# A change to a kernel

A Trainium2 kernel in raw Bass. Each change is traced through the code before it is run; then its result is given, and at the end why.

## The inputs

From the reference program:

~~~python
kernel_name = 'mk_xattn_ffn_d2_seqx_r4_3a98b7'
~~~

The reference program's inputs, by name, type and shape:

~~~text
x: float32 [4, 512, 512]
ctx_2048: float32 [4, 512, 512]
mask_BxS2_bk0: bool [4, 512]
L0_ffn_gate_w: float32 [1408, 512]
L0_ffn_up_w: float32 [1408, 512]
L0_ffn_down_w: float32 [512, 1408]
L0_ffn_gate_s: float32 [1408]
L0_ffn_up_s: float32 [1408]
L0_ffn_down_s: float32 [512]
L1_ffn_w_gate: float32 [2048, 512]
L1_ffn_w_up: float32 [2048, 512]
L1_ffn_w_down: float32 [512, 2048]
~~~

## The kernel

This version passes the check below. Parts that the changes do not touch are left out, as marked.

~~~python
import concourse.bass as bass
from concourse import mybir
from contextlib import ExitStack
T, D, B, S2 = 2048, 512, 4, 512
I0, I1 = 1408, 2048
P = 128
NT = T // P
TPB = NT // B
KD = D // P
C0, C1 = I0 // P, I1 // P
PAIRS = NT // 2
FP8_MAX, ACT_FLOOR, W_FLOOR = 448.0, 1e-4, 1e-6
# ... lines 13 to 21 left out
def fused_blocks(nc, x, ctx_t, ctx_n, mask, gate_t, up_t, down_t, gate_s, up_s, down_s,
                 wg_t, wu_t, wd_t, had512, had128, eye, half, out):
    fp32, bf16, fp16 = mybir.dt.float32, mybir.dt.bfloat16, mybir.dt.float16
# ... lines 25 to 27 left out
    AX = mybir.AxisListType
    RMAX, RADD = bass.bass_isa.ReduceOp.max, bass.bass_isa.ReduceOp.add
    with ExitStack() as ctx:
        def sb(name, shape, dt=fp32):
            return ctx.enter_context(nc.sbuf_tensor(name, shape, dt))
        def sem(name):
            return ctx.enter_context(nc.semaphore(name))
        X = sb("X", [P, NT, D])
        H512 = sb("H512", [P, KD, D], fp16)
        H128 = sb("H128", [P, P])
        I32 = sb("I32", [P, P])
        I16 = sb("I16", [P, P], fp16)
        mhalf = sb("mhalf", [P, 1])
        bn, mv, carrier, ve, rstd = {}, {}, {}, {}, {}
        for r in ("a", "b"):
            bn[r], mv[r], carrier[r] = sb("bn_" + r, [P, 2, 6]), sb("mv_" + r, [P, 2, 2]), sb("carrier_" + r, [P, 2])
            ve[r], rstd[r] = sb("ve_" + r, [P, 2, 1]), sb("rstd_" + r, [P, 2, 1])
        room = {"a": "a", "b": "b", "c": "a", "d": "b"}
        gs = sb("gs", [P, C0])
        us = sb("us", [P, C0])
        ds_bc = sb("ds_bc", [P, D])
        one_bf = sb("one_bf", [1, P], bf16)
        ones = sb("ones", [16, P])
        one_f = ones[0:1, :]
# ... lines 52 to 58 stand in the diff
        thr = sb("thr", [P, 3])
        nthr = sb("nthr", [P, 3])
        cmx = sb("cmx", [P, B, 16])
        cmx_top = sb("cmx_top", [16, B])
        cmx_diag = sb("cmx_diag", [16, B, 16])
        cinv = sb("cinv", [P, B, 16])
        csd = sb("csd", [P, B, 16])
        KB = 256
        arena = sb("arena", [P, 161 * KB])
        def cut(kb, words, dt=fp32):
            a = arena[:, int(kb * KB):int(kb * KB) + words]
            return a if dt == fp32 else a.bitcast(dt)
        gW = cut(0, 2816, fp16).rearrange("p (k i) -> p k i", k=KD)
        uW = cut(11, 2816, fp16).rearrange("p (k i) -> p k i", k=KD)
        dW = cut(22, 2816, fp16).rearrange("p (c n) -> p c n", c=C0)
# ... lines 74 to 89 stand in the diff
        xlT = cut(60, 1024, fp16).rearrange("p (k m) -> p k m", k=KD)
        b_xn = [cut(64 + 2 * t, 512) for t in range(4)]
        b_sil = [cut(72 + 2 * u, 256) for u in range(2)]
# ... lines 93 to 100 left out
        ctxs = cut(96, 16384).rearrange("p (e t k m) -> p e t k m", e=B, t=2, k=KD)
# ... lines 102 to 111 left out
        yrh = yr.bitcast(fp16).rearrange("p (c m t) -> p c m t", m=P, t=2)
# ... lines 113 to 116 left out
        d_xh = cut(20, 256, fp16).rearrange("p (k m) -> p k m", k=KD)
        d_xl = cut(21, 256, fp16).rearrange("p (k m) -> p k m", k=KD)
        d_r = cut(22, 512)
        drh = d_r.bitcast(fp16).rearrange("p (k m t) -> p k m t", m=P, t=2)
# ... lines 121 to 126 stand in the diff
        ps = ctx.enter_context(nc.psum_tensor("ps", [P, 8, 512], fp32))
        def bank(i):
            return ps[:, i, :]
        def bank4(i):
            return ps[:, i, :].rearrange("p (k m) -> p k m", k=4)
        x_in = [sem(f"x_in{e}") for e in range(B)]
        x0_in = [sem("x_in_tile0"), sem("x_in_tile1")]
        cT0_in = [sem(f"cT_in0_{b}") for b in range(KD)]
        cT_in, const_in, row_in, had_in = [sem(f"cT_in{e}") for e in range(B)], sem("const_in"), sem("row_in"), sem("had_in")
        c_round, c_pround = sem("c_round"), sem("c_pool_round")
        gu_in, dn_in = sem("gate_up_in"), sem("down_in")
        w1a_in = [sem("w1a_in0"), sem("w1a_in1")]
# ... lines 139 to 154 stand in the diff
        c_xn_r, c_tp, c_xT_r, c_sc, c_neg, c_p_r, c_ptp, c_pT_r, c_ro, c_norm, c_add = (
            sem("c_" + n) for n in ("xn_ready", "transposed", "xT_ready", "scores", "neg_max", "probs", "probs_transposed", "pT_ready", "readout", "norm", "added"))
        d_xn_r, d_tp, d_xh_r, d_xl_r, d_f, d_fsm, d_fr, d_qtp, d_qT_r, d_gu, d_sil_r, d_h_r = (
            sem("d_" + n) for n in ("xn_ready", "transposed", "xh_ready", "xl_ready", "fwht", "front_smalls", "front_rounded", "q_transposed", "qT_ready", "gate_up", "silu", "hidden"))
        d_bf0, d_bfp, d_bfl = sem("d_butterfly_first"), sem("d_butterfly_pool"), sem("d_butterfly_last_tile")
        d_htp, d_hT_r, d_y, d_Y_r, d_ysm, d_yr, d_yqtp, d_yqT_r, d_dn, d_add = (
            sem("d_" + n) for n in ("h_transposed", "hT_ready", "y_product", "Y_ready", "y_smalls", "y_rounded", "yq_transposed", "yqT_ready", "down", "added"))
        out_done = sem("out_done")
        x_v = x.rearrange("(t p) d -> p t d", p=P)
        out_v = out.rearrange("(t p) d -> p t d", p=P)
        def tile_of(t, j):
            return t[:, bass.ds(j, 1), :].rearrange("p a d -> p (a d)")
        def wait(eng, s, v):
            if not isinstance(v, int) or v > 0:
                eng.wait_ge(s, v)
        def tiles(eng, body, lead, lag, start=None, stop=None):
            first = lag + 2 + lag % 2
            end = NT - lead - (NT - lead) % 2
            for k in range(-lead if start is None else start, first):
                body(k, k % 2)
            with eng.Fori(first // 2, end // 2) as pair:
                for u in range(2):
                    body(2 * pair + u, u)
            for k in range(end, NT + lag if stop is None else stop):
                body(k, k % 2)
        def blocks(t, e):
# ... lines 181 to 186 stand in the diff
            return n % 2 + (0 if at(j, NT - 2) or at(j, NT - 1) else 6)
        def yq_bank(j, n):
            return n + (2 if at(j, NT - 3) or at(j, NT - 2) or at(j, NT - 1) else 6)
# ... lines 190 to 198 left out
        w1_src = [w.rearrange("(k p) i -> p k i", p=P) for w in (wg_t, wu_t)] + [wd_t.rearrange("(c p) n -> p c n", p=P)]
        def w1_chunk(n):
            if n < 8:
                return w1_src[n // 4][:, n % 4, :]
            return w1_src[2][:, 4 * (n - 8):4 * (n - 8) + 4, :]
        @block.sync
# ... lines 205 to 211 stand in the diff
            sp.dma_start(X[:, 0, :], x_v[:, 0, :]).then_inc(x0_in[0], 16)
            for dst, src in ((mhalf[:, :], half), (I32[:, :], eye)):
                sp.dma_start(dst, src).then_inc(const_in, 16)
            sp.dma_start(X[:, 1, :], x_v[:, 1, :]).then_inc(x0_in[1], 16)
            sp.dma_start(ctxT[:, 0, 3, :], ctx_t[0][3 * P:4 * P, :]).then_inc(cT0_in[3], 16)
            sp.dma_start(X[:, 2:4, :], x_v[:, 2:4, :]).then_inc(x_in[0], 16)
            for dst, src in ((gs[:, :], gate_s), (us[:, :], up_s), (ds_row[:, :], down_s), (cut(156, 512).bitcast(i32)[0:1, :], mask)):
                sp.dma_start(dst, src).then_inc(row_in, 16)
            sp.wait_ge(gu_in, 32)
            ctx_load(1)
            x_load(1)
            for dst, src in ((H128[:, :], had128), (H512[:, :, :], had512.rearrange("(k p) m -> p k m", p=P))):
                sp.dma_start(dst, src).then_inc(had_in, 16)
# ... lines 225 to 250 stand in the diff
                    sp.wait_ge(w1_done, n - 1)
                sp.dma_start(w1raw[n % 2], w1_chunk(n)).then_inc(w1_in[n % 2], 16)
            for j in range(NT):
                sp.wait_ge(d_add, j + 1)
                sp.dma_start(out_v[:, j, :], X[:, j, :]).then_inc(out_done, 16)
            sp.wait_ge(out_done, 16 * NT)
        @block.gpsimd
        def _(pool):
            def root(g, j, u):
                r = room[g]
                pool.wait_ge(st_step[g], 4 * j + 4)
# ... lines 262 to 278 stand in the diff
            for dst, src, done in ((gW, gate_t.rearrange("(k p) i -> p k i", p=P), gu_in),
                                   (uW, up_t.rearrange("(k p) i -> p k i", p=P), gu_in),
                                   (dW, down_t.rearrange("(c p) n -> p c n", p=P), dn_in)):
# ... lines 282 to 284 left out
            root("a", 2, 0)
            root("b", 0, 0)
            root("b", 1, 1)
# ... lines 288 to 296 stand in the diff
                    root("a", n0 + 2, 0)
                if g % 2 == 0 and e < B:
# ... lines 299 to 306 stand in the diff
            def first_tile_subtract(s):
                if s == 0:
                    pool.wait_ge(d_bf0, 2)
# ... lines 310 to 313 left out
                nc.gpsimd.tensor_tensor(b[:, :, 1, :], a[:, :, 0, :], a[:, :, 1, :], ALU.subtract).then_inc(d_bfp, 1)
            def pool_stages(j, u):
                pool.wait_ge(d_bf0, 2 * j + 2)
                for s, (src, dst) in enumerate(((HB, HA[u]), (HA[u], HD), (HD, HC[u]))):
# ... lines 318 to 324 left out
                    nc.gpsimd.tensor_tensor(b[:, :, 0, :], a[:, :, 0, :], a[:, :, 1, :], ALU.add).then_inc(d_bfp, 1)
                    nc.gpsimd.tensor_tensor(b[:, :, 1, :], a[:, :, 0, :], a[:, :, 1, :], ALU.subtract).then_inc(d_bfp, 1)
            def d_body(k, u):
# ... lines 328 to 334 left out
                elif on(k - 1):
                    pool_stages(k - 1, 1 - u)
            tiles(pool, d_body, 2, 1, stop=NT)
        def half_bank(i):
            return ps[:, i, :].bitcast(fp16).rearrange("p (c m) -> p c m", c=8)
        qT_bank = ps[:, 4, 0:256].bitcast(fp16).rearrange("p (k m) -> p k m", k=KD)
        @block.scalar
        def _(act):
# ... lines 343 to 362 stand in the diff
                wait(act, a_round, 4 * j - 4)
# ... lines 364 to 387 stand in the diff
                wait(act, b_gu, C0 * (j // 2 - 1))
                nc.scalar.activation(xhT[:, :, at:at + P], bank4(2 + j % 2), ACT.Copy).then_inc(b_xh_r, 1)
            def b_silu(g, c):
# ... lines 391 to 393 left out
                nc.scalar.activation(b_sil[n % 2], bank(n % 2)[:, 0:2 * P], ACT.Silu, scale=gs[:, c:c + 1]).then_inc(b_sil_r, 1)
            def b_high(g, c):
# ... lines 396 to 398 left out
                    wait(act, b_dn, 2 * g - 2)
                nc.scalar.activation(hh[:, c, at:at + 2 * P], b_h[n % 2], ACT.Copy).then_inc(b_hh_r, 1)
            def b_group(g):
# ... lines 402 to 438 stand in the diff
            context_scaled(0, 1)
            a_scale(0)
# ... lines 441 to 456 stand in the diff
            act.wait_ge(row_in, 64)
            for g in range(PAIRS):
                b_group(g)
            def c_body(k, u):
                w = 1 - u
                if on(k + 1):
                    act.wait_ge(c_tp, k + 2)
                    wait(act, c_sc, k)
                    nc.scalar.activation(c_xT[w], bank4(w), ACT.Copy).then_inc(c_xT_r, 1)
                if on(k - 1):
                    act.wait_ge(c_ptp, k)
                    wait(act, c_ro, k - 2)
                    nc.scalar.activation(c_pT[w], bank4(4 + w), ACT.Copy).then_inc(c_pT_r, 1)
                if at(k, NT - 2):
                    d_high(0)
                if on(k):
# ... lines 473 to 475 left out
                    nc.scalar.activation(c_p[u], bank(2 + u), ACT.Exp, bias=c_sm[:, u, 1:2], scale=SM_SCALE,
                                         accum_out=c_sm[:, u, 2:3]).then_inc(c_p_r, 1)
# ... lines 478 to 481 left out
            def d_high(j):
                act.wait_ge(d_tp, j + 1)
                wait(act, d_f, j)
                nc.scalar.activation(d_xh, bank4(front_bank(j, 0)), ACT.Copy).then_inc(d_xh_r, 1)
            def d_round(j, w):
                act.wait_ge(d_fsm, 6 * j + 6)
                wait(act, d_qtp, j)
                nc.scalar.activation(d_r, bank(front_bank(j, 1)), ACT.Copy, bias=ROUND_HALF,
                                     scale=f_sm[:, w, 3:4]).then_inc(d_fr, 1)
            def d_turned(j, w):
                act.wait_ge(d_qtp, j + 1)
                wait(act, d_gu, 4 * j - 4)
                nc.scalar.activation(d_qT[w], qT_bank, ACT.Copy, bias=-HALF_OFFSET).then_inc(d_qT_r, 1)
            tiles(act, c_body, 1, 1)
            def d_silu(k, u, n):
# ... lines 497 to 499 left out
                nc.scalar.activation(d_sil[n % 2], bank(2 * (n % 2)), ACT.Silu, scale=f_sm[:, u, 4:5]).then_inc(d_sil_r, 1)
            def y_round(j, u, i):
# ... lines 502 to 504 left out
                nc.scalar.activation(yr[:, 1024 * i:1024 * i + 1024], Y[:, 1024 * i:1024 * i + 1024], ACT.Copy,
                                     bias=ROUND_HALF, scale=y_sm[:, u, 7:8]).then_inc(d_yr, 1)
# ... lines 507 to 601 left out
        def _(dve):
            V = nc.vector
            def stats(g, j, u):
# ... lines 605 to 607 left out
                V.bn_stats(bn[r][:, u, :], tile_of(X, j)).then_inc(s, 1)
# ... lines 609 to 612 left out
                V.tensor_scalar(ve[r][:, u, :], mv[r][:, u, 1:2], LN_EPS, None, ALU.add).then_inc(s, 1)
            def norm(g, j, u, dst, ready):
                r = room[g]
                dve.wait_ge(st_rstd[g], j + 1)
                V.tensor_scalar(dst, tile_of(X, j), mv[r][:, u, 0:1], rstd[r][:, u, :], ALU.subtract, ALU.mult).then_inc(ready, 1)
            def first_context_max(b):
                dve.wait_ge(cT0_in[b], 16)
                V.tensor_reduce(cmx[:, 0, 4 * b:4 * b + 4], ctxT[:, 0, b, :].rearrange("p (n m) -> p n m", m=P), AX.X, ALU.max,
                                apply_absolute_value=True).then_inc(c_amax0, 1)
            def context_max(e):
                dve.wait_ge(cT_in[e], 16)
# ... lines 624 to 649 stand in the diff
                else:
                    dve.wait_ge(x_in[j // 4], 16)
                stats("a", j, j % 2)
# ... lines 653 to 659 stand in the diff
                dve.wait_ge(a_xn_r, j + 1)
                V.tensor_reduce(a, a_xn[u].rearrange("p (b m) -> p b m", m=P), AX.X, ALU.max,
                                apply_absolute_value=True).then_inc(a_smalls, 1)
                dve.wait_ge(a_smalls, n + 1)
                V.tensor_scalar(back, a, ACT_FLOOR, 1.0 / FP8_MAX, ALU.max, ALU.mult).then_inc(a_smalls, 1)
                dve.wait_ge(a_smalls, n + 2)
                V.reciprocal(to8, back).then_inc(a_smalls, 1)
            def a_rounding(j):
                u, n = j % 2, 4 * j
                dve.wait_ge(a_v_r, 4 * j + 4)
                wait(dve, a_round, n)
                V.tensor_scalar(a_pow.bitcast(i32), a_v[u].bitcast(i32), EXPONENT, None, ALU.bitwise_and).then_inc(a_round, 1)
                dve.wait_ge(a_round, n + 1)
                V.tensor_scalar(a_grid, a_pow, E4M3_LEAST, ROUND_E4M3, ALU.max, ALU.mult).then_inc(a_round, 1)
# ... lines 674 to 684 stand in the diff
            def b_norm(j):
                wait(dve, b_tp, j - 3)
                norm("b", j, j % 2, b_xn[j % 4], b_xn_r)
            def b_low(j):
                at = j % 4 * P
                dve.wait_ge(b_xh_r, j + 1)
                V.tensor_tensor(xlT[:, :, at:at + P], bank4(2 + j % 2), xhT[:, :, at:at + P], ALU.subtract).then_inc(b_xl_r, 1)
            V.memset(ones[:, :], 1.0).then_inc(ones_r, 1)
            V.memset(one_bf[:, :], 1.0).then_inc(ones_r, 1)
            a_stats(0)
            a_stats(1)
# ... lines 696 to 698 left out
            V.tensor_copy(I16[:, :], I32[:, :]).then_inc(eye16, 1)
            context_top(0)
# ... lines 701 to 705 left out
            context_rounding(0, 0, 0)
            a_rounding(0)
            context_grid(0, 2)
            context_rounding(0, 2, 2)
# ... lines 710 to 719 stand in the diff
            b_low(0)
            b_norm(1)
            b_low(1)
            def mask_rows():
                dve.wait_ge(row_in, 64)
# ... lines 725 to 731 stand in the diff
                dve.wait_ge(prep, 3)
                V.tensor_scalar(thr[:, :], wscale[:, :], 0.5, None, ALU.mult).then_inc(prep, 1)
                V.tensor_scalar(nthr[:, :], wscale[:, :], -0.5, None, ALU.mult).then_inc(prep, 1)
            def b_hidden(g, c):
# ... lines 736 to 738 left out
                V.scalar_tensor_tensor(b_h[n % 2], bank(n % 2)[:, 2 * P:4 * P], us[:, c:c + 1], b_sil[n % 2],
                                       ALU.mult, ALU.mult).then_inc(b_h_r, 1)
            def h_low(g, c):
# ... lines 742 to 745 left out
                V.tensor_tensor(hl[:, c, at:at + 2 * P], b_h[n % 2], hh[:, c, at:at + 2 * P], ALU.subtract).then_inc(b_hl_r, 1)
            def round_weights(n, u, i):
# ... lines 748 to 751 left out
                V.scalar_tensor_tensor(W1[:, bass.ds(n, 1), :].rearrange("p a w -> p (a w)"), w1raw[u], thr[:, bass.ds(i, 1)],
                                       b_mark[u], ALU.is_gt, ALU.subtract).then_inc(w1_done, 1)
            def b_down(j):
# ... lines 755 to 757 left out
                V.tensor_tensor(b_tmp[t % 2], bank(6 + t % 2), ds_bc[:, :], ALU.mult).then_inc(b_scaled, 1)
                dve.wait_ge(b_scaled, j + 1)
                V.tensor_tensor(tile_of(X, j), tile_of(X, j), b_tmp[t % 2], ALU.add).then_inc(b_add, 1)
            def b_group(g):
                n0, n1, more = 2 * g + 2, 2 * g + 3, g + 1 < PAIRS
                e = g // 2 + 1
                ahead = g % 2 == 0 and e < B
                for c in range(C0):
                    if c == 0 and g:
                        b_down(2 * g - 1)
                    b_hidden(g, c)
                    if c >= 1:
                        h_low(g, c - 1)
# ... lines 771 to 799 stand in the diff
                    a_residual(n1)
                    b_stats(n1)
                    if n0 + 2 < NT:
                        a_stats(n0 + 2)
                    b_norm(n1)
                    if n0 + 2 < NT:
                        a_norm(n0 + 2)
                    if g == 0:
                        dve.wait_ge(ds_r, 1)
                    b_low(n0)
                    b_down(2 * g)
                    b_low(n1)
                    if ahead:
# ... lines 813 to 816 left out
            def c_body(k, u):
# ... lines 818 to 822 left out
                if on(k - 1):
# ... lines 824 to 828 left out
                    V.tensor_tensor(c_sm[:, w, 4:5], c_sm[:, w, 3:4], valid[:, bass.ds(e, 1)], ALU.mult).then_inc(c_norm, 1)
# ... lines 830 to 838 left out
                if on(k):
                    dve.wait_ge(c_sc, k + 1)
                    wait(dve, c_p_r, k - 1)
                    V.tensor_reduce(c_sm[:, u, 0:1], bank(2 + u), AX.X, ALU.max, negate=True).then_inc(c_neg, 1)
                    dve.wait_ge(c_neg, 2 * k + 1)
                    V.tensor_scalar(c_sm[:, u, 1:2], c_sm[:, u, 0:1], SM_SCALE, None, ALU.mult).then_inc(c_neg, 1)
# ... lines 845 to 1005 left out
        def _(pe):
            M = nc.tensor.matmul
            def transposes(dst, src, eye_sb, done):
                for b in range(KD):
# ... lines 1010 to 1041 stand in the diff
                wait(pe, b_h_r, n - 1)
                for i, W in enumerate((gW, uW)):
                    for b in range(KD):
                        for part in (xhT, xlT):
                            last = M(bank(n % 2)[:, 2 * P * i:2 * P * i + 2 * P], W[:, b, c * P:c * P + P], part[:, b, at:at + 2 * P],
                                     start=(b == 0 and part is xhT), stop=(b == KD - 1 and part is xlT))
                last.then_inc(b_gu, 1)
# ... lines 1049 to 1054 stand in the diff
                    for part in (hh, hl):
                        last = M(bank(6 + j % 2), part[:, c, at:at + P], dW[:, c, :],
                                 start=(c == 0 and part is hh), stop=(c == C0 - 1 and part is hl))
                last.then_inc(b_dn, 1)
            def b_group(g):
                n0, n1, more = 2 * g + 2, 2 * g + 3, g + 1 < PAIRS
                e = g // 2 + 1
                ahead = g % 2 == 0 and e < B
                pe.wait_ge(b_xl_r, 2 * g + 2)
# ... lines 1064 to 1080 stand in the diff
                        M(bank(2)[:, 0:B], one_f, vrow[:, :], start=True, stop=True).then_inc(valid_ps, 1)
                if g == 0:
                    pe.wait_ge(dn_in, 16)
                    pe.wait_ge(ds_r, 1)
                b_down(2 * g)
                if more:
                    b_turn(n0)
                    b_turn(n1)
# ... lines 1089 to 1091 left out
            def c_body(k, u):
# ... lines 1093 to 1101 left out
                if on(k):
# ... lines 1103 to 1107 left out
                    for b in range(KD):
                        last = M(bank(2 + u), c_xT[u][:, b, :],
                                 ctxs[:, bass.ds(B - 1 - e, 1), 0, b, :].rearrange("p a m -> p (a m)"), start=False, stop=(b == KD - 1))
                    last.then_inc(c_sc, 1)
# ... lines 1112 to 1119 left out
                if on(k - 1):
# ... lines 1121 to 1123 left out
                    for b in range(KD):
                        last = M(bank(6 + w), c_pT[w][:, b, :],
                                 ctxs[:, bass.ds(B - 1 - e, 1), 1, b, :].rearrange("p a m -> p (a m)"), start=(b == 0), stop=(b == KD - 1))
                    last.then_inc(c_ro, 1)
# ... lines 1128 to 1131 left out
            def d_front(j):
# ... lines 1133 to 1136 left out
                for b in range(KD):
                    for part in (d_xh, d_xl):
                        last = M(bank(front_bank(j, 1)), part[:, b, :], H512[:, b, :],
                                 start=(b == 0 and part is d_xh), stop=(b == KD - 1 and part is d_xl))
                last.then_inc(d_f, 1)
            def q_turn(j):
                pe.wait_ge(d_fr, j + 1)
                for b in range(KD):
                    last = nc.tensor.transpose(qT_bank[:, b, :], drh[:, b, :, 0], I16[:, :])
                last.then_inc(d_qtp, 1)
            def gate_up(k, u, n):
# ... lines 1148 to 1150 left out
                for i, W in enumerate((Wg, Wu)):
                    for b in range(KD):
                        last = M(bank(2 * (n % 2) + i), d_qT[u][:, b, :], W[:, b, D * n:D * n + D],
# ... lines 1154 to 1192 left out
            def h_last_bits(j, n):
# ... lines 1194 to 1201 left out
                for b in range(4):
                    last = M(bank(y_bank(j, n))[:, b * P:b * P + P], hT[:, 4 * n + b, :], H128[:, :], start=True, stop=True)
                last.then_inc(d_y, 1)
            def yq_turn(j):
# ... lines 1206 to 1209 left out
                for n in range(2):
                    pe.wait_ge(d_yr, 2 * j + n + 1 if not at(j, NT - 1) else 2 * j + 2 * n + 2)
                    for b in range(8):
                        last = nc.tensor.transpose(half_bank(yq_bank(j, n))[:, b, :], yrh[:, 8 * n + b, :, 0], I16[:, :])
                    last.then_inc(d_yqtp, 1)
            def down(j):
                if at(j, NT - 2) or at(j, NT - 1):
                    pe.wait_ge(d_add, j - 1)
                for c in range(C1):
                    if c % 8 == 0:
                        pe.wait_ge(d_yqT_r, 2 * j + c // 8 + 1)
                    last = M(bank(down_bank(j)), yqT[:, c, :], Wd[:, c, :], start=(c == 0), stop=(c == C1 - 1))
# ... lines 1222 to 1327 left out
~~~

## The check

Each version is built for the chip and then run in the instruction-level simulator with its race detector on. The run must end, and the outputs must be finite and agree with the reference within bounds. A version can fail by a data race, a semaphore race, a deadlock, NaN or inf, wrong values, a read of memory that it has not written, or a refusal by the build. The simulator fills memory that was never written with NaN and refuses most reads of bytes that still belong to an earlier tile.

## Change 1, to the kernel above

~~~diff
--- before.py
+++ after.py
@@ -52,7 +52,7 @@
         mbias = sb("mbias", [1, B * S2], bf16)
         vrow = sb("vrow", [1, B])
         valid = sb("valid", [P, B])
-        wabs = sb("wabs", [P, 3, NT])
+        wabs = sb("wabs", [P, 3, 8])
         wsum = sb("wsum", [P, 3])
         wtot = sb("wtot", [P, 3])
         wscale = sb("wscale", [P, 3])
@@ -74,16 +74,17 @@
         mrow = cut(156, 512).bitcast(u8)[0:1, :]
         ds_row = cut(158, 512)[0:1, :]
         ctxT = cut(96, 4096).rearrange("p (e k m) -> p e k m", e=2, k=KD)
-        wdq = cut(112, 4096).rearrange("p (e k m) -> p e k m", e=2, k=KD)
+        wq = cut(112, 2048, fp16).rearrange("p (e k m) -> p e k m", e=2, k=KD)
+        ctxv = cut(120, 2048).rearrange("p (k m) -> p k m", k=KD)
         a_xn = [cut(128 + 2 * u, 512) for u in range(2)]
         a_v = [cut(132 + 2 * u, 512) for u in range(2)]
         a_pow = cut(136, 512)
         a_grid = cut(138, 512)
         a_t = cut(140, 512)
-        a_q = [cut(142 + 2 * u, 512) for u in range(2)]
-        a_xdq = [cut(146 + 2 * u, 512) for u in range(2)]
-        a_xT = [cut(150 + 2 * u, 512).rearrange("p (k m) -> p k m", k=KD) for u in range(2)]
-        w1a = [cut(84 + 6 * u, 1536).rearrange("p (w m) -> p w m", w=3) for u in range(2)]
+        a_q = [cut(142 + u, 256, fp16) for u in range(2)]
+        a_r = cut(144, 2048).rearrange("p (k m) -> p k m", k=KD)
+        a_xT = [cut(152 + u, 256, fp16).rearrange("p (k m) -> p k m", k=KD) for u in range(2)]
+        w1a = [cut(84 + 4 * u, 1024).rearrange("p (a m) -> p a m", a=2) for u in range(2)]
         hh = cut(34, 2816, fp16).rearrange("p (c m) -> p c m", c=C0)
         hl = cut(45, 2816, fp16).rearrange("p (c m) -> p c m", c=C0)
         xhT = cut(56, 1024, fp16).rearrange("p (k m) -> p k m", k=KD)
@@ -121,6 +122,7 @@
         d_qT = [cut(24 + u, 256, bf16).rearrange("p (k m) -> p k m", k=KD) for u in range(2)]
         d_sil = [cut(26 + 2 * u, 512) for u in range(2)]
         a_sm = sb("a_sm", [P, 2, 3, KD])
+        a_coef = sb("a_coef", [P, 2, 16])
         c_sm = sb("c_sm", [P, 2, 6])
         f_sm = sb("f_sm", [P, 2, 8])
         y_sm = sb("y_sm", [P, 2, 12])
@@ -139,16 +141,16 @@
         w1a_done = sem("w1a_done")
         w1_in = [sem("w1_in0"), sem("w1_in1")]
         w1_mark, w1_done = sem("w1_mark"), sem("w1_done")
-        prep, ones_r, mask_r, wdq_r, eye16 = (
-            sem(n) for n in ("prep", "ones_ready", "mask_ready", "wdq_ready", "eye16"))
+        prep, ones_r, mask_r, eye16 = (
+            sem(n) for n in ("prep", "ones_ready", "mask_ready", "eye16"))
         ds_ps, ds_r, valid_ps, valid_r = sem("ds_ps"), sem("ds_ready"), sem("valid_ps"), sem("valid_ready")
         c_amax0, c_amax, c_turned, c_top, c_all, c_small, c_scaled, c_grid = (
             sem("c_" + n) for n in ("amax0", "amax", "max_turned", "max_top", "all", "small", "scaled", "grid"))
         st_step, st_rstd = {}, {}
         for g in "abcd":
             st_step[g], st_rstd[g] = sem(g + "_stat"), sem(g + "_rstd")
-        a_xn_r, a_smalls, a_v_r, a_round, a_xdq_r, a_tp, a_xT_r, a_mm, a_add = (
-            sem("a_" + n) for n in ("xn_ready", "smalls", "v_ready", "rounding", "xdq_ready", "transposed", "xT_ready", "product", "added"))
+        a_xn_r, a_smalls, a_v_r, a_round, a_coef_r, a_tp, a_xT_r, a_mm, a_sc, a_two, a_sum, a_add = (
+            sem("a_" + n) for n in ("xn_ready", "smalls", "v_ready", "rounding", "coef_ready", "transposed", "xT_ready", "product", "scaled", "two_scaled", "summed", "added"))
         b_xn_r, b_tp, b_xh_r, b_xl_r, b_gu, b_sil_r, b_h_r, b_hh_r, b_hl_r, b_dn, b_scaled, b_add = (
             sem("b_" + n) for n in ("xn_ready", "transposed", "xh_ready", "xl_ready", "gate_up", "silu", "hidden", "hid_hi", "hid_lo", "down", "scaled", "added"))
         ctx2_in = sem("ctx2_in")
@@ -181,6 +183,22 @@
             return t[:, e, :, :].rearrange("p k (n m) -> p (k n) m", m=P)
         def spread(t, e):
             return t[:, e, :].unsqueeze(2).to_broadcast([P, 16, P])
+        def on_act(j):
+            return 2 if j < 2 else 4
+        def scaled(j):
+            return 4 * max(j - 2, 0) + 2 * min(j, 2)
+        def a_bank(j, b):
+            return (((2, 3, 5, 6), (0, 1, 7, 5))[j] if j < 2 else ((2, 3, 5, 7), (6, 2, 3, 5))[j % 2])[b]
+        def context_ready(eng, e, b):
+            if e == 0:
+                s, v = (c_pround, 2) if b == 1 else (c_round, 2 * b + 2 if b == 0 else 2 * b)
+            else:
+                s, v = (c_pround, 4 * e + 2 * b) if b < 2 else (c_round, 4 * e + 2 * b)
+            eng.wait_ge(s, v)
+        def context_used(eng, e):
+            eng.wait_ge(c_pround, 4 * e + 2)
+            eng.wait_ge(c_round, 4 * e + 6)
+        turn_half = ps[:, 4, 0:256].bitcast(fp16).rearrange("p (k m) -> p k m", k=KD)
         def at(k, n):
             return isinstance(k, int) and k == n
         def turn_bank(j, n):
@@ -205,7 +223,7 @@
         def _(sp):
             def ctx_load(e):
                 if e >= 2:
-                    sp.wait_ge(wdq_r, KD * (e - 1))
+                    context_used(sp, e - 2)
                 sp.dma_start(ctxT[:, e % 2, :, :], ctx_t[e].rearrange("(k p) m -> p k m", p=P)).then_inc(cT_in[e], 16)
             def x_load(e):
                 sp.dma_start(X[:, TPB * e:TPB * e + TPB, :], x_v[:, TPB * e:TPB * e + TPB, :]).then_inc(x_in[e], 16)
@@ -225,26 +243,29 @@
             x_load(2)
             x_load(3)
             def w1a_load(k):
+                i, m = k // 8, k % 8
                 if k >= 2:
-                    sp.wait_ge(w1a_done, 3 * (k - 1))
-                for i in range(2):
-                    sp.dma_start(w1a[k % 2][:, i, :], w1_src[i][:, k // 4, D * (k % 4):D * (k % 4) + D]).then_inc(w1a_in[k % 2], 16)
-                sp.dma_start(w1a[k % 2][:, 2, :], w1_src[2][:, k, :]).then_inc(w1a_in[k % 2], 16)
-            for k in range(NT):
+                    sp.wait_ge(w1a_done, k - 1)
+                part = w1_src[2][:, 2 * m:2 * m + 2, :] if i == 2 else (
+                    w1_src[i][:, m // 2, 1024 * (m % 2):1024 * (m % 2) + 1024].rearrange("p (a n) -> p a n", a=2))
+                sp.dma_start(w1a[k % 2], part).then_inc(w1a_in[k % 2], 16)
+            for k in range(18):
                 if k == 2:
                     ctx_load(2)
-                elif k == 8:
+                elif k == 9:
                     ctx_load(3)
                 w1a_load(k)
             sp.wait_ge(mask_r, 2)
             sp.wait_ge(ds_ps, 1)
             sp.wait_ge(a_add, NT)
             for e in range(B):
+                for k in range(18 + 2 * e, min(20 + 2 * e, 24)):
+                    w1a_load(k)
                 if e:
                     sp.wait_ge(ctx2_in, 32 * e)
                 for t, src in enumerate((ctx_t, ctx_n)):
                     sp.dma_start(ctxs[:, B - 1 - e, t, :, :], src[e].rearrange("(k p) m -> p k m", p=P)).then_inc(ctx2_in, 16)
-            sp.wait_ge(w1a_done, 3 * NT)
+            sp.wait_ge(w1a_done, 24)
             sp.wait_ge(b_add, NT)
             for n in range(12):
                 if n >= 2:
@@ -262,17 +283,10 @@
                 nc.gpsimd.tensor_tensor(rstd[r][:, u, :], ve[r][:, u, :], mhalf[:, :], ALU.pow).then_inc(st_rstd[g], 1)
             def context_add(e, b):
                 pool.wait_ge(c_grid, 8 * e + (8 if e else 2 * b + 2))
-                nc.gpsimd.tensor_tensor(wdq[:, e % 2, b, :], wdq[:, e % 2, b, :], ctxT[:, e % 2, b, :], ALU.add).then_inc(c_pround, 1)
+                nc.gpsimd.tensor_tensor(ctxv[:, b, :], ctxv[:, b, :], ctxT[:, e % 2, b, :], ALU.add).then_inc(c_pround, 1)
             def context_subtract(e, b, n):
                 pool.wait_ge(c_pround, n)
-                nc.gpsimd.tensor_tensor(wdq[:, e % 2, b, :], wdq[:, e % 2, b, :], ctxT[:, e % 2, b, :], ALU.subtract).then_inc(c_pround, 1)
-            def context_back(e, b):
-                if b < 2:
-                    pool.wait_ge(c_pround, 4 * e + 2 * b)
-                else:
-                    pool.wait_ge(c_round, 4 * e + 2 * b)
-                part = wdq[:, e % 2, b, :].rearrange("p (n m) -> p n m", m=P)
-                nc.gpsimd.tensor_tensor(part, part, spread(csd, e)[:, 4 * b:4 * b + 4, :], ALU.mult).then_inc(wdq_r, 1)
+                nc.gpsimd.tensor_tensor(wq[:, e % 2, b, :], ctxv[:, b, :], ctxT[:, e % 2, b, :], ALU.subtract).then_inc(c_pround, 1)
             pool.wait_ge(const_in, 32)
             root("a", 0, 0)
             root("a", 1, 1)
@@ -288,9 +302,6 @@
             for g in range(PAIRS - 1):
                 n0, n1, e = 2 * g + 2, 2 * g + 3, g // 2 + 1
                 root("a", n1, 1)
-                if g % 2 == 1 and e < B:
-                    context_back(e, 2)
-                    context_back(e, 3)
                 root("b", n0, 0)
                 root("b", n1, 1)
                 if n0 + 2 < NT:
@@ -299,8 +310,6 @@
                     for b in range(2):
                         context_add(e, b)
                         context_subtract(e, b, 4 * e - 1 + 2 * b)
-                    context_back(e, 0)
-                    context_back(e, 1)
             pool.wait_ge(prep, 1)
             nc.gpsimd.partition_all_reduce(wtot[:, :], wsum[:, :], P, RADD).then_inc(prep, 1)
             tiles(pool, lambda k, u: on(k) and root("c", k, u), 0, 0)
@@ -343,20 +352,12 @@
             def context_scaled(e, b):
                 act.wait_ge(c_small, 2 * e + 2)
                 if b == 0:
-                    wait(act, a_mm, 4 * e - 4)
+                    if e:
+                        context_used(act, e - 1)
                 for n in range(4):
-                    last = nc.scalar.activation(wdq[:, e % 2, b, n * P:n * P + P], ctxT[:, e % 2, b, n * P:n * P + P], ACT.Copy,
+                    last = nc.scalar.activation(ctxv[:, b, n * P:n * P + P], ctxT[:, e % 2, b, n * P:n * P + P], ACT.Copy,
                                                 scale=cinv[:, e, 4 * b + n:4 * b + n + 1])
                 last.then_inc(c_scaled, 1)
-            def first_context_back(b):
-                if b == 1:
-                    act.wait_ge(c_pround, 2)
-                else:
-                    act.wait_ge(c_round, 2 * b + 2 if b == 0 else 2 * b)
-                for n in range(4):
-                    last = nc.scalar.activation(wdq[:, 0, b, n * P:n * P + P], wdq[:, 0, b, n * P:n * P + P], ACT.Copy,
-                                                scale=csd[:, 0, 4 * b + n:4 * b + n + 1])
-                last.then_inc(wdq_r, 1)
             def a_scale(j):
                 u = j % 2
                 act.wait_ge(a_smalls, 3 * j + 3)
@@ -364,24 +365,21 @@
                 for b in range(KD):
                     nc.scalar.activation(a_v[u][:, b * P:b * P + P], a_xn[u][:, b * P:b * P + P], ACT.Copy,
                                          scale=a_sm[:, u, 2, b:b + 1]).then_inc(a_v_r, 1)
-            def a_back(j):
-                u = j % 2
-                act.wait_ge(a_round, 4 * j + 4)
-                wait(act, a_tp, j - 1)
-                for b in range(KD):
-                    nc.scalar.activation(a_xdq[u][:, b * P:b * P + P], a_q[u][:, b * P:b * P + P], ACT.Copy,
-                                         scale=a_sm[:, u, 1, b:b + 1]).then_inc(a_xdq_r, 1)
             def a_evac(j):
                 act.wait_ge(a_tp, j + 1)
-                wait(act, a_mm, j - 1)
-                nc.scalar.activation(a_xT[j % 2], bank4(4), ACT.Copy).then_inc(a_xT_r, 1)
+                wait(act, a_mm, 4 * j - 4)
+                nc.scalar.activation(a_xT[j % 2], turn_half, ACT.Copy).then_inc(a_xT_r, 1)
+            def a_scaled_back(j, b):
+                act.wait_ge(a_mm, 4 * j + b + 1)
+                act.wait_ge(a_coef_r, j + 1)
+                wait(act, a_add, j)
+                for n in range(4):
+                    last = nc.scalar.activation(a_r[:, b, n * P:n * P + P], bank(a_bank(j, b))[:, n * P:n * P + P], ACT.Copy,
+                                                scale=a_coef[:, j % 2, 4 * b + n:4 * b + n + 1])
+                last.then_inc(a_sc, 1)
             def weight_sums(k):
-                if k >= NT:
-                    return
-                act.wait_ge(w1a_in[k % 2], 48 * (k // 2) + 48)
-                for i in range(3):
-                    nc.scalar.activation(w1a[k % 2][:, i, :], w1a[k % 2][:, i, :], ACT.Abs,
-                                         accum_out=wabs[:, i, k:k + 1]).then_inc(w1a_done, 1)
+                act.wait_ge(w1a_in[k % 2], 16 * (k // 2) + 16)
+                nc.scalar.activation(w1a[k % 2], w1a[k % 2], ACT.Abs, accum_out=wabs[:, k // 8, k % 8:k % 8 + 1]).then_inc(w1a_done, 1)
             def b_evac(j):
                 at = j % 4 * P
                 act.wait_ge(b_tp, j + 1)
@@ -402,37 +400,44 @@
                 n0, n1, more = 2 * g + 2, 2 * g + 3, g + 1 < PAIRS
                 e = g // 2 + 1
                 ahead = g % 2 == 0 and e < B
-                sums = (0, 0, 3, 5, 8, 10, 13, 16)
                 for c in range(C0):
                     b_silu(g, c)
                     if c >= 1:
                         b_high(g, c - 1)
                     if more:
-                        if c == 2:
-                            a_back(n0)
-                        if c == 4:
+                        if c == 3:
                             a_evac(n0)
                             a_scale(n1)
                         if c == 7:
-                            a_back(n1)
-                        if c == 8:
                             a_evac(n1)
-                        if c in (0, 6, 9):
-                            k = sums[g] + (0, 6, 9).index(c)
-                            if k < sums[g + 1]:
-                                weight_sums(k)
-                    elif c == 6:
-                        act.wait_ge(valid_ps, 1)
-                        nc.scalar.activation(valid[:, :], bank(2)[:, 0:B], ACT.Copy).then_inc(valid_r, 1)
+                        if 4 <= c <= 6:
+                            a_scaled_back(n0, c - 4)
+                        if c == 7:
+                            a_scaled_back(n0, 3)
+                        if c >= 8:
+                            a_scaled_back(n1, c - 8)
+                    else:
+                        if c == 6:
+                            act.wait_ge(valid_ps, 1)
+                            nc.scalar.activation(valid[:, :], bank(2)[:, 0:B], ACT.Copy).then_inc(valid_r, 1)
+                        if 1 <= c <= 6:
+                            weight_sums(17 + c)
                 b_high(g, C0 - 1)
                 if more:
+                    a_scaled_back(n1, 3)
                     if ahead:
                         for b in range(KD):
                             context_scaled(e, b)
                     if n0 + 2 < NT:
                         a_scale(n0 + 2)
+                    if not ahead:
+                        for k in range(3 * g - 3, 3 * g):
+                            weight_sums(k)
                     b_evac(n0)
                     b_evac(n1)
+                    if ahead and g:
+                        for k in range(3 * g - 3, 3 * g):
+                            weight_sums(k)
             for b in range(KD - 1):
                 act.dma_start(ctxT[:, 0, b, :], ctx_t[0][b * P:b * P + P, :]).then_inc(cT0_in[b], 16)
             context_scaled(0, 0)
@@ -441,16 +446,14 @@
             context_scaled(0, 2)
             context_scaled(0, 3)
             a_scale(1)
-            first_context_back(0)
-            a_back(0)
-            first_context_back(1)
             a_evac(0)
-            first_context_back(2)
-            a_back(1)
-            first_context_back(3)
             act.wait_ge(ds_ps, 1)
             nc.scalar.activation(ds_bc[:, :], bank(7), ACT.Copy).then_inc(ds_r, 1)
             a_evac(1)
+            a_scaled_back(0, 2)
+            a_scaled_back(0, 3)
+            a_scaled_back(1, 2)
+            a_scaled_back(1, 3)
             a_scale(2)
             b_evac(0)
             b_evac(1)
@@ -624,26 +627,26 @@
                 V.tensor_reduce(cmx[:, e, :], blocks(ctxT, e % 2), AX.X, ALU.max, apply_absolute_value=True).then_inc(c_amax, 1)
             def context_top(e):
                 dve.wait_ge(c_turned, e + 1)
-                V.tensor_reduce(cmx_top[:, e:e + 1], ps[0:16, 2, 0:P], AX.X, ALU.max).then_inc(c_top, 1)
+                V.tensor_reduce(cmx_top[:, e:e + 1], ps[0:16, 4, 2 * P:3 * P], AX.X, ALU.max).then_inc(c_top, 1)
                 dve.wait_ge(c_top, 2 * e + 1)
                 V.tensor_scalar(cmx_diag[:, e, :], I32[0:16, 0:16], cmx_top[:, e:e + 1], None, ALU.mult).then_inc(c_top, 1)
             def context_scales(e):
                 dve.wait_ge(c_all, e + 1)
-                V.tensor_scalar(csd[:, e, :], ps[:, 2, 256:272], W_FLOOR, 1.0 / FP8_MAX, ALU.max, ALU.mult).then_inc(c_small, 1)
+                V.tensor_scalar(csd[:, e, :], ps[:, 4, 384:400], W_FLOOR, 1.0 / FP8_MAX, ALU.max, ALU.mult).then_inc(c_small, 1)
                 dve.wait_ge(c_small, 2 * e + 1)
                 V.reciprocal(cinv[:, e, :], csd[:, e, :]).then_inc(c_small, 1)
             def context_grid(e, b):
-                w, grid = wdq[:, e % 2, b, :], ctxT[:, e % 2, b, :]
+                w, grid = ctxv[:, b, :], ctxT[:, e % 2, b, :]
                 dve.wait_ge(c_scaled, 4 * e + b + 1)
                 V.tensor_scalar(grid.bitcast(i32), w.bitcast(i32), EXPONENT, None, ALU.bitwise_and).then_inc(c_grid, 1)
                 dve.wait_ge(c_grid, 8 * e + 2 * b + 1)
                 V.tensor_scalar(grid, grid, E4M3_LEAST, ROUND_E4M3, ALU.max, ALU.mult).then_inc(c_grid, 1)
             def context_rounding(e, b, n):
-                w, grid = wdq[:, e % 2, b, :], ctxT[:, e % 2, b, :]
+                w, grid = ctxv[:, b, :], ctxT[:, e % 2, b, :]
                 dve.wait_ge(c_grid, 8 * e + 2 * b + 2)
                 V.tensor_tensor(w, w, grid, ALU.add).then_inc(c_round, 1)
                 dve.wait_ge(c_round, n + 1)
-                V.tensor_tensor(w, w, grid, ALU.subtract).then_inc(c_round, 1)
+                V.tensor_tensor(wq[:, e % 2, b, :], w, grid, ALU.subtract).then_inc(c_round, 1)
             def a_stats(j):
                 if j < 2:
                     dve.wait_ge(x0_in[j], 16)
@@ -653,7 +656,6 @@
             def a_norm(j):
                 u = j % 2
                 wait(dve, a_v_r, 4 * j - 4)
-                wait(dve, a_xdq_r, 4 * j - 4)
                 norm("a", j, u, a_xn[u], a_xn_r)
                 n = 3 * j
                 a, back, to8 = (a_sm[:, u, i, :] for i in range(3))
@@ -674,11 +676,30 @@
                 dve.wait_ge(a_round, n + 2)
                 V.tensor_tensor(a_t, a_v[u], a_grid, ALU.add).then_inc(a_round, 1)
                 dve.wait_ge(a_round, n + 3)
-                wait(dve, a_xdq_r, 4 * j - 4)
+                wait(dve, a_tp, j - 1)
                 V.tensor_tensor(a_q[u], a_t, a_grid, ALU.subtract).then_inc(a_round, 1)
+            def a_scales(j):
+                u, e = j % 2, j // 4
+                dve.wait_ge(a_smalls, 3 * j + 2)
+                dve.wait_ge(c_small, 2 * e + 1)
+                wait(dve, a_sc, scaled(j - 1))
+                V.tensor_tensor(a_coef[:, u, :].rearrange("p (b n) -> p b n", b=KD), csd[:, e, :].rearrange("p (b n) -> p b n", b=KD),
+                                a_sm[:, u, 1, :].unsqueeze(2).to_broadcast([P, KD, 4]), ALU.mult).then_inc(a_coef_r, 1)
+            def a_two_scaled(j):
+                dve.wait_ge(a_mm, 4 * j + 2)
+                dve.wait_ge(a_coef_r, j + 1)
+                first = a_bank(j, 0)
+                for_two = a_coef[:, j % 2, 0:8].unsqueeze(2).to_broadcast([P, 8, P])
+                V.tensor_tensor(a_r[:, 0:2, :].rearrange("p b (n m) -> p (b n) m", m=P),
+                                ps[:, first:first + 2, :].rearrange("p b (n m) -> p (b n) m", m=P), for_two, ALU.mult).then_inc(a_two, 1)
             def a_residual(j):
-                dve.wait_ge(a_mm, j + 1)
-                V.tensor_tensor(tile_of(X, j), tile_of(X, j), bank(5), ALU.add).then_inc(a_add, 1)
+                dve.wait_ge(a_sc, scaled(j + 1))
+                if j < 2:
+                    dve.wait_ge(a_two, j + 1)
+                V.tensor_tensor(a_r[:, 0:2, :], a_r[:, 0:2, :], a_r[:, 2:4, :], ALU.add).then_inc(a_sum, 1)
+                for i in range(2):
+                    dve.wait_ge(a_sum, 2 * j + i + 1)
+                    V.tensor_tensor(tile_of(X, j), tile_of(X, j), a_r[:, i, :], ALU.add).then_inc(a_add if i else a_sum, 1)
             def b_stats(j):
                 dve.wait_ge(a_add, j + 1)
                 stats("b", j, j % 2)
@@ -710,10 +731,14 @@
             a_rounding(1)
             context_grid(0, 3)
             context_rounding(0, 3, 4)
+            a_scales(0)
+            a_scales(1)
             a_stats(2)
+            a_two_scaled(0)
             a_norm(2)
             a_residual(0)
             b_stats(0)
+            a_two_scaled(1)
             a_residual(1)
             b_norm(0)
             b_stats(1)
@@ -725,7 +750,7 @@
                 V.tensor_reduce(vrow[:, :], mrow[:, :].rearrange("p (e m) -> p e m", e=B), AX.X, ALU.max).then_inc(mask_r, 1)
                 V.tensor_scalar(mbias[:, :], mrow[:, :], 1.0, -MASKED, ALU.subtract, ALU.mult).then_inc(mask_r, 1)
             def weight_scales():
-                dve.wait_ge(w1a_done, 3 * NT)
+                dve.wait_ge(w1a_done, 24)
                 V.tensor_reduce(wsum[:, :], wabs[:, :, :], AX.X, ALU.add).then_inc(prep, 1)
                 dve.wait_ge(prep, 2)
                 V.tensor_scalar(wscale[:, :], wtot[:, :], 1.0 / (D * I1), Q_EPS, ALU.mult, ALU.max).then_inc(prep, 1)
@@ -771,29 +796,32 @@
                     if more:
                         if c == 0:
                             a_rounding(n0)
+                            a_scales(n0)
+                        if c == 1:
+                            a_stats(n1)
                         if c == 2:
-                            a_stats(n1)
-                        if c == 3:
                             a_norm(n1)
                         if c == 5:
                             a_rounding(n1)
+                            a_scales(n1)
                         if c == 7:
                             a_residual(n0)
+                        if c == 8:
                             b_stats(n0)
                         if c == 9:
                             b_norm(n0)
                         if ahead:
-                            if c == 4:
+                            if c == 3:
                                 context_max(e)
+                            if c == 6:
+                                context_top(e)
                             if c == 8:
-                                context_top(e)
-                            if c == 10:
                                 context_scales(e)
-                        elif e < B and c in (1, 4):
-                            context_rounding(e, 2 + c // 4, 4 * e + 2 + 2 * (c // 4))
+                        elif e < B and c in (1, 3):
+                            context_rounding(e, 2 + c // 2, 4 * e + 2 + 2 * (c // 2))
                         elif g == 6 and c == 6:
                             mask_rows()
-                    elif c == 2:
+                    elif c == 9:
                         weight_scales()
                 h_low(g, C0 - 1)
                 if more:
@@ -1010,32 +1038,38 @@
                     last = nc.tensor.transpose(dst[:, b, :], src[:, b * P:b * P + P], eye_sb)
                 last.then_inc(done, 1)
             def a_turn(j):
-                pe.wait_ge(a_xdq_r, 4 * j + 4)
+                pe.wait_ge(a_round, 4 * j + 4)
                 wait(pe, a_xT_r, j)
-                transposes(bank4(4), a_xdq[j % 2], I32[:, :], a_tp)
+                transposes(turn_half, a_q[j % 2], I16[:, :], a_tp)
             def a_product(j):
                 e, u = j // 4, j % 2
                 pe.wait_ge(a_xT_r, j + 1)
-                wait(pe, a_add, j)
+                if j >= 2 and u == 0:
+                    pe.wait_ge(b_scaled, j - 2)
                 for b in range(KD):
                     if e == 0 or j % 4 == 0:
-                        pe.wait_ge(wdq_r, KD * e + b + 1)
-                    last = M(bank(5), a_xT[u][:, b, :], wdq[:, e % 2, b, :], start=(b == 0), stop=(b == KD - 1))
-                last.then_inc(a_mm, 1)
+                        context_ready(pe, e, b)
+                    if j == 1 and b == 2:
+                        pe.wait_ge(ds_r, 1)
+                    if j == 1 and b == 3:
+                        pe.wait_ge(a_sc, 1)
+                    if j >= 2 and u == 1 and b:
+                        pe.wait_ge(a_sc, scaled(j - 1) + b)
+                    M(bank(a_bank(j, b)), a_xT[u][:, b, :], wq[:, e % 2, b, :], start=True, stop=True).then_inc(a_mm, 1)
             def max_turn(e):
                 if e == 0:
                     pe.wait_ge(c_amax0, KD)
                 else:
                     pe.wait_ge(c_amax, e)
-                nc.tensor.transpose(ps[0:16, 2, 0:P], cmx[:, e, :], I32[:, :]).then_inc(c_turned, 1)
+                nc.tensor.transpose(ps[0:16, 4, 2 * P:3 * P], cmx[:, e, :], I32[:, :]).then_inc(c_turned, 1)
             def max_spread(e):
                 pe.wait_ge(c_top, 2 * e + 2)
-                M(ps[:, 2, 256:272], ones[:, :], cmx_diag[:, e, :], start=True, stop=True).then_inc(c_all, 1)
+                M(ps[:, 4, 384:400], ones[:, :], cmx_diag[:, e, :], start=True, stop=True).then_inc(c_all, 1)
             def b_turn(j):
                 pe.wait_ge(b_xn_r, j + 1)
                 wait(pe, b_xl_r, j - 1)
-                if j % 2 == 0:
-                    pe.wait_ge(c_small, 2 * min((j + 2) // 4, B - 1) + 2)
+                if j >= 2:
+                    pe.wait_ge(a_sc, scaled(j // 2 * 2 + 1) + 2 + j % 2)
                 transposes(bank4(2 + j % 2), b_xn[j % 4], I32[:, :], b_tp)
             def gate_up_b(g, c):
                 n, at = C0 * g + c, g % 2 * 2 * P
@@ -1049,6 +1083,8 @@
             def b_down(j):
                 g, at = j // 2, j % 4 * P
                 wait(pe, b_scaled, j - 1)
+                if j + 2 < NT:
+                    pe.wait_ge(a_sc, scaled(j // 2 * 2 + 3) + (1 if j % 2 == 0 else 0))
                 for c in range(C0):
                     if j % 2 == 0:
                         pe.wait_ge(b_hl_r, C0 * g + c + 1)
@@ -1064,17 +1100,17 @@
                 for c in range(C0):
                     gate_up_b(g, c)
                     if more:
-                        if c == 4:
+                        if c == 2:
                             a_turn(n0)
+                        if c == 3:
+                            a_product(n0)
                         if c == 6:
-                            a_product(n0)
-                        if c == 8:
                             a_turn(n1)
-                        if c == 10:
+                        if c == 7:
                             a_product(n1)
-                        if ahead and c == 6:
+                        if ahead and c == 5:
                             max_turn(e)
-                        if ahead and c == 9:
+                        if ahead and c == 7:
                             max_spread(e)
                     elif c == 4:
                         pe.wait_ge(mask_r, 2)
~~~

### Trace

1. Hunks in order.
- `wabs` shrinks to [P,3,8].
- Arena: `wq` is fp16 at 112..120 KiB, `ctxv` at 120..128, `a_q` at 142..144, `a_r` at 144..152, `a_xT` at 152..154, `w1a` at 84..92.
- New `a_coef`. `wdq_r` and `a_xdq_r` go; `a_coef_r`, `a_sc`, `a_two`, `a_sum` come.
- New helpers `scaled`, `a_bank`, `context_ready`, `context_used`, and `turn_half` (bank 4, words 0..255).
- SP: 24 weight loads, six of them late.
- Pool: `context_back` goes; the subtract writes `wq`.
- ACT: `a_scaled_back` for blocks of each tile, and `weight_sums` regrouped.
- DVE: max reads move from bank 2 to bank 4; `a_scales`, `a_two_scaled` and a three-step `a_residual` appear; slots c move.
- PE: fp16 turns, four one-block products into four banks, max turn and spread in bank 4, new waits.

2. Arena sizes. `wq` has 2·4·512 fp16 = 8 KiB, `a_r` 2048 words = 8 KiB, and `mrow` starts at 156. Nothing overlaps. `ctxs` for e=0 lands at 144..160 after `a_add` reaches 16, which follows every `a_r` read. Closed.

3. Weight sums. ACT g=1..6 does `range(3*g-3, 3*g)`, which is 0..17; g=7 does 17+c for c=1..6, which is 18..23. Load k waits `w1a_done` ≥ k-1, so sum k-2 has freed the slot. Each slot's semaphore has one DMA in flight: 16 for k=0, 32 for k=2, 192 for k=22. Columns k//8, k%8 fill all 24. Load 18 needs `a_add` 16, which g=6 gives, before ACT reaches g=7 c=1. DVE waits for 24 at c=9, after ACT c=6. No cycle appears.

4. Do the context counts agree? For e=0, Pool gives 2 on `c_pround` and DVE gives 2, 4, 6 on `c_round` for blocks 0, 2, 3, as `context_ready` asks. For e=1, Pool runs 3..6 (subtract waits 3 and 5) and DVE rounds with n=6 and n=8, ending at 10. `context_used(1)` asks 6 and 10. For e=3, Pool ends at 14 and DVE at 18; both formulas fit.

5. `context_scaled` lost its wait on `a_mm`. Can e=2 overwrite `wq` slot 0 while tile 3 still reads it? ACT issues `context_scaled(2,·)` after its own g=0 wait on `a_mm` ≥ 16 in `a_scaled_back(3,3)`. DVE then waits `c_scaled` and Pool waits `c_grid`, so the order is carried. e=3 follows tile 7 likewise.

6. `ctx_load(3)` at k=9 follows load 8, which waits `w1a_done` 7, given in g=3. The DMA is wanted by `context_max(3)` in g=4 c=3. Sum 8 needs load 8 only. No deadlock.

7. Prologue banks. Tile 0 uses (2,3,5,6), tile 1 (0,1,7,5). Tile 1 block 2 waits `ds_r` before bank 7; block 3 waits `a_sc` 1, which is tile 0 block 2, bank 5. `a_two_scaled` reads banks 2,3 and 0,1 after `a_mm` 2 and 6. `b_turn(0)` waits `b_xn_r`, later on DVE than the tile 0 reads. `a_sc` totals 2 then 4, as `scaled(1)` and `scaled(2)` give.

8. Steady banks, g=1 (tiles 4 and 5). Tile 4 uses (2,3,5,7) after `b_scaled` ≥ 2, so tile 1 has left bank 7. Tile 5 uses (6,2,3,5); its blocks 1..3 wait `a_sc` 13, 14, 15, with `scaled(4)`=12, so tile 4 blocks 0..2 are out. `b_down(2)` waits `scaled(5)+1`=17, tile 5's bank 6. `b_turn(4)` waits 18 and `b_turn(5)` 19, matching banks 2 and 3. For g=0, `pe.wait_ge(b_scaled, 0)` is trivially met.

9. Wait cycle, group middle. PE c=3 product waits ACT `a_evac(n0)` at c=3, which needs PE c=2. ACT `a_scale(n1)` needs DVE `a_norm(n1)` at c=2. PE c=6 turn needs DVE c=5. PE c=7 needs ACT c=6. DVE c=7 `a_residual(n0)` needs ACT c=7; ACT c=8 needs that `a_add`. All point backward; no cycle.

10. `a_r` and `a_coef` reuse. ACT waits `a_add` ≥ j before writing `a_r`. `a_scales(j)` waits `scaled(j-1)`, all of tile j-2. `a_sum` values 2j+1 and 2j+2 match two increments a tile. Operands: one PSUM input per DVE product, SBUF outputs, fp16 transpose to an fp16 view. Legal.

11. Arithmetic. Each product covers one 128-row block; column group n is scaled by csd[4b+n] times the row's block scale. The four are summed. E4M3 grid values fit fp16. Values agree.

12. Bank 4 now holds `turn_half`, the max turn (words 256..383) and the spread (384..399). Are the engines kept apart? `max_turn(e)` at PE c=5 follows `a_product(n0)`, which waited `a_xT_r`, so ACT's evacuation of n0 is over. `max_spread` at c=7 follows `a_product(n1)`, which waited for `a_evac(n1)`, and also waits `c_top`. The next `a_turn` follows a later DVE rounding. These three close.

13. `context_top(e)` at DVE c=6 remains, in g=0, 2, 4. It reads `ps[0:16, 4, 2 * P:3 * P]` after `c_turned`. PE at c=6 issues `a_turn(n1)`, writing bank 4 on all partitions. Its waits are `a_round` ≥ 4·n1+4, met at DVE c=5, and `a_xT_r` ≥ n1, met by `a_evac(n0)`. Neither implies `c_top`. `context_top` waits nothing from `a_tp`. In g=0, tile 3's transposes and the reduce of e=1 have no order.

14. ACT is similar. `a_evac(n1)` at c=7 reads bank 4 after `a_tp`. `b_high(6)` needs hidden 6; DVE after hidden 6 runs `h_low(5)` and then `context_top`. ACT after hidden 6 runs `b_high(6)` and then `a_evac(n1)`. The two reads can fall together. Columns differ, but the Trainium skill's PSUM page says two engines on one bank and quadrant collide, reads against reads included. The old code had the max traffic in bank 2, guarded by `b_turn`'s `c_small` wait, and the turns in bank 4.

15. In the prologue, `context_top(0)` precedes `a_rounding(0)` on DVE, and `a_turn(0)` waits on that; ordered. PE's prologue lines are left out.

16. Weighing. Counts, slots, values and wait cycles close. What stays open is bank 4 in groups 0, 2 and 4: the DVE max read against PE's turn of n1 and ACT's evacuation. The bytes are disjoint, so a purely byte-based detector would let it pass. By the bank rule it is a conflict that nothing orders, and it is the fault forecast.

Verdict before the run: it fails with a data race (chance of passing: 50 in 100).

### Result

The version failed with a data race.

~~~text
PsumBankConflict: PSUM bank conflict (core 0): PE WRITE(ps) and the earlier DVE READ(ps) both use PSUM bank 4, partitions 0-31, and nothing orders them: the earlier instruction is DVE instruction #112 and engine PE is only synchronized with DVE instructions through #108.
Prior Instruction I-2557 : DVE TensorReduce wait:S[c_max_turned]>=2 out=[dt.float32@cmx_top_set+1:[[4, 16], [1, 1]]] in=[dt.float32@ps_set+2304:[[4096, 16], [1, 128]]] op=AluOpType.max axis=AxisListType.X  update:S[c_max_top]++1
Current Instruction I-5067 :  PE Matmult wait:S[a_xT_ready]>=3 out=[dt.float16@ps_set+4096:[[8192, 128], [1, 128]]] in=[dt.float16@I16_set:[[128, 128], [1, 128]], dt.float16@arena_set+73216:[[82432, 128], [1, 128]]] start_tensor_calc=True stop_tensor_calc=True is_transpose=True tile_size=(128, 128) tile_position=(0, 0) 
~~~

## Trying a fix

Step 13 found it. `c_max_turned` >= 2 marks `context_top(1)`, DVE #112; `a_xT_ready` >= 3 marks `a_turn(3)` on PE, known only through #108. Both use bank 4. A `c_top` wait before `a_turn(n1)` orders the pair, and through `a_tp` also orders step 14's ACT read.

~~~diff
--- before.py
+++ after.py
@@ -1106,4 +1106,6 @@
                             a_product(n0)
                         if c == 6:
+                            if ahead:
+                                pe.wait_ge(c_top, 2 * e + 1)
                             a_turn(n1)
                         if c == 7:
~~~

The reduce of context e raises `c_top` to 2e+1, so tile n1's turn starts after that bank read, and `a_evac(n1)` follows through `a_tp`. The new risk is a wait cycle: `context_top(e)` needs `max_turn(e)` from PE c=5 and hidden block 6 from `gate_up_b(g, 6)`, both issued before the wait. The second `c_top` increment follows the first. `context_scales` is kept apart by `a_xT_r` and the later `a_round`. A hidden second fault in left-out lines is the remaining doubt. Chance of passing: 85 in 100.

The patched version passed the check.

The run bears out the missing order between the max read and tile n1's turn; it does not test step 14's ACT pair by itself. The patch cures the fault and keeps the maximum in bank 4; the patched version was not run on a chip. In groups 0, 2 and 4, PE's `a_turn(n1)` and the PE work behind it now wait for the reduce. The printed lines show no second place to mend.

## Why change 1 failed

Two engines must be ordered on a shared PSUM bank and partition group, even at disjoint columns. That rule comes from the message, and the Trainium skill's PSUM page says the same. Before the change the maximum had bank 2, which `b_turn` entered only after `c_small`. On a chip the page gives `PSUM_COLLISION` and mostly wrong read data if the two accesses overlap in time; not run.

The trace in hindsight. The forecast was right, and step 13 decided it.

Step 9 is incomplete in "PE c=7 needs ACT c=6". That holds for block 3, whose `a_sc` wait is met by `a_scaled_back(n0, 2)` at c=6, but `a_product(n1)` first waits for `a_xT_r`, given by `a_evac(n1)` at ACT c=7. Step 12 has this right, and no cycle follows, because `a_evac(n1)` and the ACT work before it need from PE only what PE issues before that product, such as `gate_up_b(g, 7)` and `a_turn(n1)`.

The result settles step 16's doubt about disjoint bytes: the check works by bank. Step 14's ACT read against the DVE read is likely a fault too, but no run reported it, and it rests partly on the left-out waits of `b_high`. In the patched version the two are ordered, since `a_evac(n1)` waits for `a_tp`, which the held turn raises. Step 15 leaves PE's prologue open.

To carry over. When a small PSUM result is moved into unused columns of a busy bank, list every engine access to that bank. For each pair on different engines that shares a 32-partition group, find the waits that order it, since disjoint columns do not separate them.
